# A change to a kernel

A Trainium2 kernel in raw Bass. Each change is traced through the code before it is run; then its result is given, and at the end why.

## The inputs

The reference program's inputs, by name, type and shape:

~~~text
x: float32 [4096, 128]
adj: float32 [4096, 4096]
L0_gnn_kernel: float32 [128, 128]
L0_gnn_bias: float32 [128]
L0_gnn_beta: float32 [4096]
L1_gnn_H_v: float32 [128, 1]
L2_gnn_W: float32 [128, 256]
L2_gnn_b: float32 [128]
L3_gnn_Wq: float32 [128, 128]
L3_gnn_bq: float32 [128]
L3_gnn_Wk: float32 [128, 128]
L3_gnn_bk: float32 [128]
L3_gnn_Wv: float32 [128, 128]
L3_gnn_bv: float32 [128]
L3_gnn_Ws: float32 [128, 128]
L3_gnn_bs: float32 [128]
L3_gnn_Wb: float32 [384, 1]
~~~

## The kernel

This version passes the check below. Parts that the changes do not touch are left out, as marked.

~~~python
from contextlib import ExitStack
import numpy as np
import concourse.bass as bass
from concourse import mybir
F32 = mybir.dt.float32
BF16 = mybir.dt.bfloat16
F16 = mybir.dt.float16
I32 = mybir.dt.int32
ALU = mybir.AluOpType
ACT = mybir.ActivationFunctionType
AX = mybir.AxisListType
P = 128
N = 4096
T = N // P
NB = 8
BW = N // NB
TB = BW // P
NQ = 4
MQ = T // NQ
SEEN = 2 * (NQ - 1)
H = 4
C = P // H
NC = N // P
QC = 4
QW = QC * P
# ... lines 26 to 32 stand in the diff
ZERO_ROW = NB * P * T * TB
FT = 8
GROUPS = T // FT
FIN_LINKS = 1 + 7 * GROUPS
EPS = 1e-5
NEG = -1e30
HIGH = 1e30
LOW = 0.1 * NEG
SCALE = float(np.float32(1.0) / np.float32(np.sqrt(C)))
def build(nc, x, adj_rows, k0, b0, beta, hv, w2, b2, wq, bq, wkvs, bkvs, wb, out, h1_table, h2_table, kv_table,
          adj_table, mask_table):
    ctx = ExitStack()
    with ctx:
        def sb(name, shape, dt=F32):
            return ctx.enter_context(nc.sbuf_tensor(name, shape, dt))
        def sem(name):
            return ctx.enter_context(nc.semaphore(name))
# ... lines 50 to 55 left out
        ident = sb("ident", [P, P])
# ... lines 57 to 77 left out
        work = sb("work", [P, 31240])
# ... lines 79 to 92 left out
        stage = sb("stage", [P, NBUF, QC], I32)
        node_flat = sb("node_flat", [P, FLAT * QC], I32)
# ... lines 95 to 105 left out
        step_at = sb("step_at", [P, STEPS])
        steps = sb("steps", [P, 1])
        stepsi = sb("stepsi", [P, 1], I32)
# ... lines 109 to 116 left out
        adj_flat = sb("adj_flat", [P, FLAT * QC], I32)
        pairs = sb("pairs", [P, 2 * NB + 1], I32)
        ring = work[:, 0:4 * 4096].rearrange("p (q m n) -> p q m n", q=NQ, m=MQ)
        selfterm = work[:, 16384:20480].rearrange("p (t f) -> p t f", t=T)
        degp = work[:, 20480:22528].rearrange("p (q n) -> p q n", q=NQ)
        half_sum = work[:, 16384:18432].rearrange("p (m n) -> p m n", m=MQ // 2)
        quarter_sum = work[:, 18432:19456].rearrange("p (m n) -> p m n", m=MQ // 4)
        hbeta = work[:, 19456:19968].rearrange("p (t f) -> p t f", t=TB)
        upd = work[:, 22528:23040].rearrange("p (t f) -> p t f", t=TB)
        inv = work[:, 23040:23044]
        ag = work[:, 30216:31240].rearrange("p (h c n) -> p h c n", h=4, c=HALF)
# ... lines 128 to 146 stand in the diff
        acc3 = work[:, 25344:29700].rearrange("p (t h c) -> p t h c", t=T + 1, h=H)
        fin = work[:, 8704:12800].rearrange("p (v t f) -> p v t f", v=4, t=FT)
        qT = work[:, 20480:24704]
# ... lines 150 to 157 stand in the diff
        flag_ready = sem("flag_ready")
        slot_seen = sem("slot_seen")
        place_done = sem("place_done")
        place_read = sem("place_read")
        coded_ready = sem("coded_ready")
        list_done = sem("list_done")
        list_out = sem("list_out")
        fold_done = sem("fold_done")
# ... lines 166 to 172 left out
        ag_all = sem("ag_all")
        padded = sem("padded")
        bounds_ready = sem("bounds_ready")
        staged = {k: sem(f"staged{k}") for k in range(4)}
        ag_full = [sem(f"ag_full{h}") for h in range(4)]
        ag_stored = [sem(f"ag_stored{h}") for h in range(4)]
        qv_ready = sem("qv_ready")
        qv_done = sem("qv_done")
# ... lines 181 to 188 stand in the diff
        mean_done = sem("mean_done")
        lgT_ready = sem("lgT_ready")
        lg_done = sem("lg_done")
        mx_ready = {k: sem(f"mx_ready{k}") for k in (1, 3)}
        e_ready = {k: sem(f"e_ready{k}") for k in (1, 3)}
        al_ready = {k: sem(f"al_ready{k}") for k in (1, 3)}
        eT_done = {k: sem(f"eT_done{k}") for k in (1, 3)}
        eT_out = {k: sem(f"eT_out{k}") for k in (1, 3)}
        eT_outd = sem("eT_outd")
# ... lines 198 to 200 left out
        cap_ready = sem("cap_ready")
        mk_ready = sem("mk_ready")
        mk_free = sem("mk_free")
        mk_stored = [sem(f"mk_stored{b}") for b in range(NBUF)]
# ... lines 205 to 209 left out
        oT_out = sem("oT_out")
        o_done = sem("o_done")
# ... lines 212 to 230 left out
        link_sum = sem("link_sum")
        slot_full = [sem(f"slot_full{q}") for q in range(NQ)]
        slot_used = [sem(f"slot_used{q}") for q in range(NQ)]
        slot_summed = [sem(f"slot_summed{q}") for q in range(NQ)]
        agg_done = sem("agg_done")
        agg_out = sem("agg_out")
        up_done = sem("up_done")
        up_used = sem("up_used")
# ... lines 239 to 245 stand in the diff
            primed += [mx_ready[k], e_ready[k], e_ready[k], al_ready[k], eT_done[k], eT_out[k]]
        link_ln = sem("link_ln")
        link_up = sem("link_up")
        link_m = sem("link_m")
        link_u = sem("link_u")
        NLD = 15
        def wait(eng, s, value):
            if isinstance(value, int) and value <= 0:
                return
            eng.wait_ge(s, value)
        def settle(eng):
            eng.nop(nofuse=True)
        def each_tile(eng, body, n=T):
            for b in range(TB):
                body(b, b)
            with eng.Fori(1, n // TB) as i:
                for b in range(TB):
                    body(TB * i + b, b)
        def overlapped(eng, head, tail, lead=1, n=T):
# ... lines 265 to 269 left out
            with eng.Fori(1, n // TB - 1) as i:
# ... lines 271 to 277 left out
        def rows_stored(eng, k, t, b):
            wait(eng, row_stored[b], 4 * T * (k - 1) + 4 * (t - b))
        def wide_row(v):
            return v.rearrange("p (a f) -> p a f", a=1).to_broadcast([P, FT, P])
        def turned_out(i):
            return 2 if i == 0 else 7 * i - 2
        def blended(i):
            return 11 + 7 * i if i < GROUPS - 1 else FIN_LINKS
        class Quad:
            def __init__(self, turn, b):
                self.turn, self.b, self.q = turn + b // NBUF, b % NBUF, NBUF * turn + b
# ... lines 289 to 304 stand in the diff
            def __init__(self, dve, s, per, turn=0):
                self.dve, self.s, self.per, self.base, self.n = dve, s, per, per * turn, 0
            def __call__(self, ins):
                self.n += 1
                assert self.n <= self.per
                ins.then_inc(self.s, 1)
                self.dve.wait_ge(self.s, self.base + self.n)
                settle(self.dve)
            def end(self):
                assert self.n == self.per, self.n
        @block.sync
        def _(sp):
# ... lines 317 to 357 left out
            def adj_read(eng, k, q):
                if k == 3:
                    eng.wait_ge(s_read, H * q + 1)
                else:
                    s, n = {1: (lgT_ready, 1), 2: (pv_done[2], 2)}[k]
                    eng.wait_ge(s, q + n)
            def load_adj(k):
                def load(g):
                    q, b = g.q, g.b
                    if k == 3:
                        t = quad_value(sp, quad_tile, q, T)
                        sp.dma_start(mk[:, b, :], mask_table[bass.ds(q * P, P), :]).then_inc(ac_full[k][b], 16)
                        sp.dma_start(qs[:, b, :], qT[:, bass.ds(t * P, P)]).then_inc(ac_full[k][b], 16)
                        return
                    sp.dma_start(ac[:, b, :, :], adj_table[bass.ds(q * P + P, P), :]
                                 .rearrange("p (c n) -> p c n", c=QC)).then_inc(ac_full[k][b], 16)
                def store_mask(g):
                    sp.wait_ge(mk_ready, g.q + 3)
                    settle(sp)
                    sp.dma_start(mask_table[bass.ds(g.q * P, P), :], mk[:, g.b, :]).then_inc(mk_stored[g.b], 16)
                def mask_stored(g):
                    sp.wait_ge(mk_stored[g.b], 16 * (g.turn + 1))
                    settle(sp)
                    sp.sem_inc(mk_free, 1)
                def step(g):
                    adj_read(sp, k, g.q)
                    load(g.ahead(NBUF - 1))
                    if k == 1:
                        store_mask(g)
                        mask_stored(g)
# ... lines 388 to 393 stand in the diff
                    for n in range(NBUF - 1):
                        sp.dma_start(mask_table[bass.ds((end.q + n) * P, P), :], mk[:, 0, :]).then_inc(mk_all, 16)
# ... lines 396 to 402 stand in the diff
            last = sp.value_load(pairs[0:1, 2 * NB:2 * NB + 1], min_val=1, max_val=QUADS // 2)
            for n in range(BEHIND):
                sp.dma_start(adj_table[bass.ds(last * (2 * P) + (n + 3) * P, P), :].rearrange("p (c n) -> p c n", c=QC),
                             zeros[:, :].rearrange("p (a n) -> p a n", a=1).to_broadcast([P, QC, P])).then_inc(pads, 16)
            store_rows(1)
            sp.wait_ge(tables_ready, 1)
            sp.wait_ge(pads, 16 * (5 + BEHIND))
# ... lines 410 to 417 left out
            for i in range(GROUPS):
                sp.wait_ge(link_e[3], blended(i))
                sp.dma_start(out[FT * P * i:FT * P * (i + 1), :].rearrange("(t p) f -> p t f", p=P),
                             x_sb[:, FT * i:FT * i + FT, :]).then_inc(fin_out, 16)
            sp.wait_ge(fin_out, 16 * GROUPS)
        @block.gpsimd
        def _(pool):
# ... lines 425 to 432 left out
            nc.gpsimd.iota(step_at[:, :], [[NBUF, STEPS]], 0, 0, True).then_inc(iotas, 1)
# ... lines 434 to 440 left out
            nc.gpsimd.memset(ident[:, :], 0.0).then_inc(cst, 1)
# ... lines 442 to 445 left out
            nc.gpsimd.affine_select(out=ident[:, :], in_=ident[:, :], compare_op=ALU.not_equal, fill=1.0,
# ... lines 447 to 461 left out
            def place_quad(i, n):
                nc.gpsimd.tensor_copy(stage[:, n, :], adj_flat[:, bass.ds(2 * QC * i + QC * n, QC)]).then_inc(staged[0], 1)
# ... lines 464 to 485 left out
            with pool.Fori(0, 2 * NB) as n:
                pool.wait_ge(list_read, 2 * n + 4)
                settle(pool)
                first = pool.value_load(pairs[0:1, bass.ds(n, 1)], min_val=0, max_val=QUADS // 2)
                end = pool.value_load(pairs[0:1, bass.ds(n + 1, 1)], min_val=1, max_val=QUADS // 2)
                with pool.Fori(first, end) as i:
                    gather_pair(i)
            last = pool.value_load(pairs[0:1, 2 * NB:2 * NB + 1], min_val=1, max_val=QUADS // 2)
            gather_pair(last)
            half_gathered(last + 1, 3)
            store_half(last, 3)
            for h in range(3):
                pool.wait_ge(ag_stored[h], 16 * last + 32)
                settle(pool)
            pool.wait_ge(ag_stored[3], 16 * last + 32)
            settle(pool)
            pool.sem_inc(ag_all, 1)
            def gather_nodes(k):
                rows, table = {1: (hg1, h1_table), 2: (hg2, h2_table), 3: (kvg, kv_table)}[k]
                def place_index(g):
                    nc.gpsimd.tensor_copy(stage[:, g.b, :], node_flat[:, bass.ds(QC * g.q, QC)]).then_inc(staged[k], 1)
                def gather(g):
                    q, b = g.q, g.b
                    pool.wait_ge(staged[k], q + 1)
                    settle(pool)
                    for c in range(QC):
# ... lines 512 to 519 stand in the diff
                    settle(pool)
                    gather(g.ahead(NBUF - 1))
                for b in range(NBUF):
                    place_index(Quad(0, b))
                pool.wait_ge(tables_ready, 1)
                for b in range(TB):
# ... lines 526 to 534 stand in the diff
            pool.wait_ge(pads, 16 * (5 + BEHIND))
            gather_nodes(1)
            gather_nodes(2)
            pool.wait_ge(link_e[2], T // FT)
            nc.gpsimd.memset(acc3, 0.0).then_inc(state_reset[3], 1)
            gather_nodes(3)
            pool.wait_ge(wb_ready, 1)
            pool.wait_ge(post_done[3], T)
            for i in range(GROUPS):
                rows = xr[:, FT * i:FT * i + FT, :]
                wait(pool, xz_ready, i - 1)
                nc.gpsimd.tensor_tensor(xw[:, i % 2, :, :], rows, wide_row(wb_bc[:, P:2 * P]), ALU.mult).then_inc(xw_ready, 1)
            for i in range(GROUPS):
                rows = slice(FT * i, FT * i + FT)
                nc.gpsimd.tensor_tensor(x_sb[:, rows, :], x_sb[:, rows, :], xr[:, rows, :], ALU.add).then_inc(xs_ready, 1)
            pool.wait_ge(xs_ready, GROUPS)
            for i in range(GROUPS):
                rows = slice(FT * i, FT * i + FT)
# ... lines 553 to 555 left out
        def _(act):
# ... lines 557 to 613 left out
            grown, nbest, alpha, part = (sm[:, 3 + NBUF * n:3 + NBUF * n + NBUF] for n in range(1, 5))
            def exps1(g):
# ... lines 616 to 619 left out
                nc.scalar.activation(alpha[:, b:b + 1], grown[:, b:b + 1], ACT.Exp).then_inc(al_ready[1], 1)
                nc.scalar.activation(e1[:, b % 2, :], ps[:, b % 2, :], ACT.Exp, bias=nbest[:, b:b + 1],
                                     accum_out=part[:, b:b + 1]).then_inc(e_ready[1], 1)
            def mask1(g):
                act.wait_ge(mk_free, g.q + 1)
                nc.scalar.activation(mk[:, g.b, :], ps[:, g.b % 2, :], ACT.Relu, bias=half_neg[:, 0:1],
                                     scale=-1.0).then_inc(mk_ready, 1)
            def turned1(g):
                act.wait_ge(eT_done[1], g.q + 2)
                act.wait_ge(pv_done[1], g.q + 2)
                nc.scalar.activation(eT[:, :, 0, :], ps[:, 3, :].rearrange("p (c n) -> p c n", c=QC),
                                     ACT.Copy).then_inc(eT_out[1], 1)
            def step1(g):
                turned1(g)
                exps1(g.ahead(1))
                mask1(g.ahead(1))
            use_exp()
            act.wait_ge(tables_ready, 1)
            exps1(Quad(0, 0))
            mask1(Quad(0, 0))
            each_quad(act, step1)
# ... lines 641 to 647 left out
            grown3, nbest3, alpha3, part3 = (sm[:, NBUF * H * (n + 1):NBUF * H * (n + 2)].rearrange("p (b h) -> p b h", b=NBUF)
# ... lines 649 to 660 left out
            def turned3(g, c):
                act.wait_ge(eT_done[3], QC * g.q + c + 2)
                act.wait_ge(pv_done[3], g.q + 2)
                nc.scalar.activation(eT[:, c, :, :], ps[:, 5, :].rearrange("p (h n) -> p h n", h=H),
                                     ACT.Copy).then_inc(eT_out[3], 1)
            def outputs3(g):
                act.wait_ge(pv_done[3], g.q + 3)
                act.wait_ge(o_done, g.q + 1)
                nc.scalar.activation(outT[:, :], ps[:, 7, 0:P], ACT.Copy).then_inc(oT_out, 1)
            def step3(g):
                turned3(g, 2)
                exps3(g.ahead(1), (1, 2, 3))
                rescale(g.ahead(1))
                outputs3(g)
                turned3(g.ahead(1), 0)
                keys(g.ahead(3))
                exps3(g.ahead(2), (0,))
            use_exp()
            keys(Quad(0, 0))
            keys(Quad(0, 1))
            exps3(Quad(0, 0), range(H))
            rescale(Quad(0, 0))
            turned3(Quad(0, 0), 0)
            keys(Quad(0, 2))
            exps3(Quad(0, 1), (0,))
            each_quad(act, step3)
            def row_sums(i):
                act.wait_ge(xw_ready, i + 1)
                for j in range(FT):
                    ins = nc.scalar.activation(xw[:, i % 2, j, :], xw[:, i % 2, j, :], ACT.Copy,
                                               accum_out=xz[:, FT * i + j:FT * i + j + 1])
                ins.then_inc(xz_ready, 1)
            def exps_of(i):
                zeds = zed3[:, FT * i:FT * i + FT]
# ... lines 695 to 702 left out
        def _(dve):
# ... lines 704 to 708 left out
            def moments(k, count):
                if count is not None:
# ... lines 711 to 716 left out
                link(nc.vector.tensor_tensor(d, d, d, ALU.mult))
                link(nc.vector.tensor_scalar(a, a, 1.0 / P, EPS, ALU.mult, ALU.add))
                link(nc.vector.scalar_tensor_tensor(v, d, 0.25, a, ALU.mult, ALU.add))
# ... lines 720 to 723 left out
                link(nc.vector.scalar_tensor_tensor(nmean[:, :], a, -0.5, rstd[:, :], ALU.mult, ALU.mult))
                link(nc.vector.tensor_copy(lnw[:, 1, :], rstd[:, :]))
                link.end()
                nc.vector.tensor_copy(lnw[:, 0, :], nmean[:, :]).then_inc(ln_ready, 1)
            def node_terms(k):
                def score(t, b):
                    dve.wait_ge(ht_ready[1], t + 1)
                    wait(dve, post_done[1], t)
                    nc.vector.tensor_tensor_reduce(out=junk, in0=h_t[:, b, 0:P], in1=hv_bc[:, :], scale=1.0,
                                                   scalar=0.0, op0=ALU.mult, op1=ALU.add,
                                                   accum_out=h_t[:, b, P:P + 1]).then_inc(post_done[1], 1)
                def products(t, b):
# ... lines 736 to 738 left out
                    if k == 2:
                        nc.vector.tensor_copy(kvrow[:, b, 0:P], ps[:, bank, P:2 * P])
                        ins = nc.vector.tensor_tensor(acc[:, t, :], ps[:, bank, 0:P], b2_bc[:, :], ALU.add)
# ... lines 742 to 752 left out
            def place(nb):
# ... lines 754 to 757 left out
                link(nc.vector.tensor_tensor_scan(flat(run), flat(gate), of_tile, 0.0, ALU.mult, ALU.add))
# ... lines 759 to 761 left out
                link(nc.vector.scalar_tensor_tensor(flat(pos), flat(flag), -2.0 * N, flat(pos), ALU.mult, ALU.add))
# ... lines 763 to 774 left out
                link(nc.vector.tensor_tensor_scan(ends4[:, :], ones[:, 0:TB], quads[:, :], last_end[:, 0:1],
                                                  ALU.mult, ALU.add))
                nc.vector.tensor_copy(ends[:, bass.ds(nb * TB + 1, TB)], ends4[:, :])
                link(nc.vector.tensor_copy(bounds[:, bass.ds(nb * TB + 1, TB)], ends4[:, :]))
                link(nc.vector.tensor_scalar(pairs[:, bass.ds(2 * nb + 1, 2)], bounds[:, bass.ds(nb * TB + 2, TB // 2, step=2)], 1,
                                             None, ALU.logical_shift_right))
                link.end()
            def code(nb, j):
# ... lines 783 to 790 left out
                nc.vector.tensor_tensor(coded[:, b, 0, :, :], coded[:, b, 1, :, :], iota_r[:, :]
                                        .rearrange("p (a m) -> p a m", a=1).to_broadcast([P, NC, T]), ALU.mult).then_inc(coded_ready, 1)
# ... lines 793 to 795 left out
            def lists(nb, j):
                n = nb * TB + j
                link = Link(dve, link_l, 1, n)
                begin = dve.value_load(bounds[0:1, bass.ds(n, 1)], min_val=0, max_val=QUADS - NP)
                place = bass.ds(QC * begin, NC)
# ... lines 801 to 804 left out
                nc.vector.scalar_tensor_tensor(idxf[:, 0, :], got, -0.5 * N, there, ALU.add, ALU.mult)
                link(nc.vector.scalar_tensor_tensor(idxf[:, 1, :], got, row0[:, bass.ds(n, 1)], there, ALU.add, ALU.mult))
                nc.vector.tensor_scalar(node_flat[:, place], idxf[:, 0, :], float(N), None, ALU.add)
                nc.vector.tensor_scalar(adj_flat[:, place], idxf[:, 1, :], float(TB), float(ZERO_ROW), ALU.mult,
                                        ALU.add).then_inc(list_read, 1)
                link.end()
            def number_quads():
# ... lines 812 to 817 left out
                link(nc.vector.tensor_tensor(qcmp[:, :, :], ends_in, qcmp[:, :, :], ALU.mult))
# ... lines 819 to 822 left out
                for n, (v, table) in enumerate(((tile, quad_tile), (first, quad_first))):
                    if n:
                        dve.wait_ge(qv_done, n)
                    for c in range(3):
                        ins = nc.vector.tensor_scalar(qdiag[:, c, :], ident[:, :], v[:, c:c + 1], None, ALU.mult)
# ... lines 828 to 830 left out
                link(nc.vector.tensor_scalar(cap[:, :], quad_first[:, :], LOW - HIGH, HIGH, ALU.mult, ALU.add))
                link(nc.vector.tensor_scalar(step_at[:, :], step_at[:, :], ends[:, T:T + 1], None, ALU.is_lt))
                link(nc.vector.tensor_reduce(steps[:, :], step_at[:, :], AX.X, ALU.add))
                link.end()
                nc.vector.tensor_copy(stepsi[:, :], steps[:, :]).then_inc(tables_ready, 1)
                dve.wait_ge(tables_ready, 1)
            def reduce_slot(nb, q):
# ... lines 838 to 847 left out
                link.end()
                nc.vector.tensor_tensor(degp[:, q, :], quarter_sum[:, 0, :], quarter_sum[:, 1, :],
                                        ALU.add).then_inc(slot_summed[q], 1)
            def update(nb):
# ... lines 852 to 858 left out
                for j in range(TB):
                    ins = nc.vector.scalar_tensor_tensor(upd[:, j, :], got[:, j, :], inv[:, j:j + 1],
                                                         x_sb[:, nb * TB + j, :], ALU.mult, ALU.add)
# ... lines 862 to 865 left out
                link.end()
                row_stats(1, nb)
            def block0(nb, last):
                for q in range(NQ):
                    reduce_slot(nb, q)
                    if last is not None:
                        if q == 0:
                            place(last)
                        else:
                            list_quarters(last, q - 1)
                        code(last, q)
                        if q > 1:
                            lists(last, q - 2)
# ... lines 879 to 882 left out
                if last is not None:
                    list_quarters(last, TB - 1)
                    lists(last, TB - 2)
                    lists(last, TB - 1)
# ... lines 887 to 896 left out
            link(nc.vector.tensor_tensor(halves, ident[:, 0:2 * NC], ident[:, 2 * NC:4 * NC], ALU.add))
            nc.vector.tensor_tensor(sel[:, :], halves[:, 0:NC], halves[:, NC:2 * NC], ALU.add)
            link(nc.vector.tensor_scalar(row0[:, :], row0[:, :], 0.5 * N * TB, 1.0 / TB, ALU.add, ALU.mult))
            link.end()
# ... lines 901 to 923 left out
            want = sm[:, 0:1]
            best, grown, nbest, alpha, part = (sm[:, 3 + NBUF * n:3 + NBUF * n + NBUF] for n in range(5))
            def logits(g):
                q, b = g.q, g.b
                adj_loaded(dve, 1, g)
                nodes_gathered(dve, 1, g)
                dve.wait_ge(lgT_ready, q + 1)
                wait(dve, lg_done, q)
                link = Link(dve, link_a, 1, q)
                link(nc.vector.tensor_scalar(neg, ac[:, b, :, :].rearrange("p c n -> p (c n)"), 0.0, NEG,
# ... lines 934 to 940 stand in the diff
                q, b = g.q, g.b
                old = best[:, (b - 1) % NBUF:(b - 1) % NBUF + 1]
                capped = cap[:, bass.ds(q, 1)]
                dve.wait_ge(lg_done, q + 2)
                link = Link(dve, link_m, 2, q)
                link(nc.vector.tensor_reduce(want, ps[:, b % 2, :], AX.X, ALU.max))
                link(nc.vector.scalar_tensor_tensor(best[:, b:b + 1], old, capped, want, ALU.min, ALU.max))
                link.end()
                nc.vector.scalar_tensor_tensor(grown[:, b:b + 1], old, capped, best[:, b:b + 1], ALU.min, ALU.subtract)
                nc.vector.tensor_scalar(nbest[:, b:b + 1], best[:, b:b + 1], -1.0, None, ALU.mult).then_inc(mx_ready[1], 1)
            def add_up(g):
                q, b = g.q, g.b
                t = quad_value(dve, quad_tile, q, T)
                total = totals[:, bass.ds(t, 1), :].rearrange("p t a -> p (t a)")
                dve.wait_ge(al_ready[1], q + 2)
                dve.wait_ge(e_ready[1], q + 3)
                settle(dve)
# ... lines 958 to 964 stand in the diff
            def finish1():
                link = Link(dve, link_e[1], 1 + GROUPS)
                def update(i):
                    for t in range(FT * i, FT * i + FT):
                        ins = nc.vector.scalar_tensor_tensor(x_sb[:, t, :], acc[:, t, :], rden[:, t, :], x_sb[:, t, :],
                                                             ALU.mult, ALU.add)
                    link(ins)
                link(nc.vector.reciprocal(rden[:, :, :], totals[:, 0:T, :]))
                for i in range(GROUPS):
                    update(i)
                    for t in range(FT * i, FT * i + FT):
                        ins = nc.vector.bn_stats(stats[:, t, :], x_sb[:, t, :])
# ... lines 977 to 984 stand in the diff
            dve.wait_ge(post_done[1], T + 1)
            nc.vector.memset(sm[:, 3:3 + NBUF], 0.0)
            nc.vector.memset(totals[:, :, :], 1.0)
            nc.vector.tensor_copy(acc, hmean.rearrange("p (a f) -> p a f", a=1)
                                  .to_broadcast([P, T + 1, P])).then_inc(state_reset[1], 1)
# ... lines 990 to 995 stand in the diff
            finish1()
            dve.wait_ge(stat_done2, 1)
            moments(2, None)
            node_terms(2)
            def step2(g):
                q, b = g.q, g.b
                t = quad_value(dve, quad_tile, q, T)
                dve.wait_ge(pv_done[2], q + 3)
                settle(dve)
                nc.vector.tensor_tensor(acc[:, t, :], acc[:, t, :], ps[:, b, 0:P], ALU.add).then_inc(pv_read[2], 1)
                dve.wait_ge(pv_read[2], q + 3)
                settle(dve)
            nc.vector.memset(acc[:, T:T + 1, :], 0.0).then_inc(state_reset[2], 1)
            dve.wait_ge(state_reset[2], 2)
            each_quad(dve, step2)
            with dve.Fori(0, T // FT) as i:
                link = Link(dve, link_e[2], 1, i)
                tiles = bass.ds(FT * i, FT)
                xs = x_sb[:, tiles, :]
                link(nc.vector.scalar_tensor_tensor(xs, acc[:, tiles, :], 0.0, xs, ALU.max, ALU.add))
                link.end()
                for j in range(FT):
                    ins = nc.vector.bn_stats(stats[:, FT * i + j, :], x_sb[:, FT * i + j, :])
                ins.then_inc(stat_done2, 1)
            dve.wait_ge(stat_done2, T // FT + 1)
            moments(3, None)
            node_terms(3)
            best3, grown3, nbest3, alpha3, part3, capped3 = (
                sm[:, NBUF * H * (n + 1):NBUF * H * (n + 2)].rearrange("p (b h) -> p b h", b=NBUF) for n in range(6))
            per_head = (lambda v, n: v.rearrange("p (h a) -> p h a", a=1).to_broadcast([P, H, n]))
            def scores(g):
# ... lines 1027 to 1033 stand in the diff
                    settle(dve)
                    nc.vector.tensor_tensor_reduce(out=e[:, b % 2, h, :], in0=ps[:, 1 + h, :], in1=mk[:, b, :], scale=1.0,
                                                   scalar=capped3[:, b, h:h + 1], op0=ALU.subtract, op1=ALU.max,
                                                   accum_out=best3[:, b, h:h + 1]).then_inc(s_read, 1)
            def maxima3(g):
                q, b = g.q, g.b
                dve.wait_ge(s_read, H * q + H + 1)
                settle(dve)
                nc.vector.tensor_tensor(grown3[:, b, :], capped3[:, b, :], best3[:, b, :], ALU.subtract)
                nc.vector.tensor_scalar(nbest3[:, b, :], best3[:, b, :], -SCALE, None, ALU.mult).then_inc(mx_ready[3], 1)
                nc.vector.tensor_scalar(capped3[:, (b + 1) % NBUF, :], best3[:, b, :], cap[:, bass.ds(q + 1, 1)], None,
                                        ALU.min).then_inc(cap_ready, 1)
            def turned3(g, c):
                dve.wait_ge(eT_done[3], QC * g.q + c + 2)
                dve.wait_ge(pv_done[3], g.q + 2)
                nc.vector.tensor_copy(eT[:, c, :, :], ps[:, 6, :].rearrange("p (h n) -> p h n", h=H)).then_inc(eT_outd, 1)
            def add_up3(g):
# ... lines 1051 to 1058 left out
                link(nc.vector.tensor_tensor(heads, heads, per_head(alpha3[:, b, :], C + 1), ALU.mult))
                link.end()
                nc.vector.tensor_tensor(total, total, part3[:, b, :], ALU.add)
                dve.wait_ge(o_done, q + 2)
# ... lines 1063 to 1067 left out
            def finish3():
# ... lines 1069 to 1071 left out
                def zeds(i):
                    return zed3[:, FT * i:FT * i + FT]
                def outputs(i):
                    tiles = slice(FT * i, FT * i + FT)
                    link(nc.vector.tensor_tensor(out_of(i).rearrange("p t (c h) -> p t h c", h=H),
                                                 acc3[:, tiles, :, 0:C],
                                                 rden3[:, tiles, :].rearrange("p t (h a) -> p t h a", a=1)
                                                 .to_broadcast([P, FT, H, C]), ALU.mult))
                    link(nc.vector.tensor_tensor(prodw, out_of(i), wide_row(wb_bc[:, 0:P]), ALU.mult))
                    link(nc.vector.tensor_reduce(zeds(i), prodw, AX.X, ALU.add))
                    dve.wait_ge(xz_ready, i + 1)
                    nc.vector.tensor_tensor(zeds(i), zeds(i), xz[:, FT * i:FT * i + FT], ALU.add).then_inc(z_ready, 1)
                def blend(i):
                    tiles = slice(FT * i, FT * i + FT)
# ... lines 1086 to 1089 left out
                    link(nc.vector.tensor_tensor(out_of(i), xr[:, tiles, :], zeds(i).rearrange("p (t a) -> p t a", a=1)
                                                 .to_broadcast([P, FT, P]), ALU.mult))
# ... lines 1092 to 1098 left out
                link.end()
            def step3(g):
                turned3(g, 3)
                scores(g.ahead(2))
                maxima3(g.ahead(2))
                turned3(g.ahead(1), 1)
                add_up3(g)
            nc.vector.tensor_tensor(wb_bc[:, 0:P], wb_bc[:, 0:P], wb_bc[:, 2 * P:3 * P], ALU.add)
            nc.vector.tensor_tensor(wb_bc[:, P:2 * P], wb_bc[:, P:2 * P], wb_bc[:, 2 * P:3 * P],
                                    ALU.subtract).then_inc(wb_ready, 1)
            nc.vector.memset(sm[:, NBUF * H:2 * NBUF * H], 0.0)
            dve.wait_ge(state_reset[3], 2)
            nc.vector.memset(acc3[:, :, :, C:C + 1], 1.0).then_inc(state_reset[3], 1)
# ... lines 1112 to 1122 stand in the diff
        @block.tensor
        def _(pe):
            mm = nc.tensor.matmul
            pe.wait_ge(cst, 5)
            pe.wait_ge(iotas, 12)
            pe.wait_ge(ld, 16 * NLD)
            def project(k):
                def add_rows(t, b):
                    pe.wait_ge(ht_ready[1], t + 1)
                    mm(ps[:, 6, 0:P], ones[:, :], h_t[:, b, 0:P], start=isinstance(t, int) and t == 0,
                       stop=False).then_inc(mean_done, 1)
                def turn(t, b):
                    pe.wait_ge(ht_ready[k], t + 1)
                    wait(pe, hT_ready, T * (k - 2) + t - 1)
                    nc.tensor.transpose(ps[:, b % 2, 0:P], h_t[:, b, 0:P], ident[:, :]).then_inc(tr_done, 1)
                def multiply(t, b):
# ... lines 1139 to 1141 left out
                    if k == 2:
                        ins = mm(ps[:, bank, 0:2 * P], rows, w2_sb[:, :, :].rearrange("p a o -> p (a o)"), start=True, stop=True)
                    else:
                        wait(pe, q_out, t - 1)
                        mm(ps[:, bank, 0:3 * P], rows, wkvs_sb[:, :], start=True, stop=True)
                        ins = mm(ps[:, bank + 2, 0:P], wq_sb[:, :], rows, start=True, stop=True)
# ... lines 1148 to 1150 left out
                else:
                    overlapped(pe, turn, multiply)
            def places(nb):
# ... lines 1154 to 1156 left out
                mm(ps[:, 5, 128:256], tri[:, :], flags, start=True, stop=True)
                mm(ps[:, 5, 256:384], ones_b[:, :], flags, start=True, stop=True).then_inc(place_done, 1)
            def a_list(nb, j):
# ... lines 1160 to 1162 left out
                for m in range(T):
                    g = m % 4
                    ins = mm(ps[NC * g:NC * g + NC, 7 if j % 2 else 3, 0:P], coded[:, j % 2, 0, :, m], onehot[:, j % 2, :, m],
                             start=(m < 4), stop=(m >= T - 4))
                ins.then_inc(list_done, 1)
            def fold(nb, j):
                pe.wait_ge(list_out, nb * TB + j + 1)
                mm(ps[:, 7 if j % 2 else 3, P:P + NC], quarters[:, j % 2, :], sel[:, :], start=True, stop=True).then_inc(fold_done, 1)
            def block0(nb, last):
                pe.wait_ge(agg_out, 1 + nb)
                if last is not None:
                    places(last)
                for q in range(NQ):
                    pe.wait_ge(slot_full[q], 16 * (nb + 1))
                    for m in range(MQ):
                        ins = mm(ps[:, 0, :], h_sb[:, q * MQ + m, :], ring[:, q, m, :],
# ... lines 1179 to 1181 left out
                    else:
                        pe.wait_ge(hbeta_ready, nb + 1)
                        for j in range(TB):
                            ins = mm(ps[:, 0, j * P:(j + 1) * P], hbeta[:, j, :], ident[:, :], start=False, stop=(j == TB - 1))
                        ins.then_inc(agg_done, 1)
                    if last is not None:
                        if q:
                            fold(last, q - 1)
                        if q < NQ - 1:
                            a_list(last, q)
                for q in range(NQ):
                    pe.wait_ge(slot_summed[q], nb + 1)
                for j in range(TB):
                    for q in range(NQ):
                        ins = mm(ps[:, 6, j:j + 1], degp[:, q, j * P:(j + 1) * P], ones[:, 0:1],
                                 start=(q == 0), stop=(q == NQ - 1))
                ins.then_inc(deg_done, 1)
                if last is not None:
                    a_list(last, NQ - 1)
                pe.wait_ge(up_used, 1 + nb)
                pe.wait_ge(agg_out, nb + 2)
                for j in range(TB):
                    ins = mm(ps[:, 1, j * P:(j + 1) * P], aggT[:, j * P:(j + 1) * P], k0_sb[:, :], start=True, stop=True)
                ins.then_inc(up_done, 1)
                if last is not None:
                    fold(last, NQ - 1)
# ... lines 1208 to 1218 left out
            mm(ps[:, 6, 0:P], zeros[:, :], ident[:, :], start=False, stop=True).then_inc(mean_done, 1)
            for n in range(2):
                pe.wait_ge(qv_ready, n + 1)
                if n:
                    pe.wait_ge(link_q, 7)
                mm(ps[:, 1, 0:3 * P], ones[:, :], qdiag[:, :, :].rearrange("p c n -> p (c n)"), start=True,
                   stop=True).then_inc(qv_done, 1)
            pe.wait_ge(tables_ready, 1)
            def logits(g):
                q, b = g.q, g.b
# ... lines 1229 to 1235 stand in the diff
                pe.wait_ge(e_ready[1], q + 3)
                pe.wait_ge(eT_out[1], q + 1)
                for c in range(QC):
                    ins = nc.tensor.transpose(ps[:, 3, c * P:(c + 1) * P], e1[:, b % 2, c * P:(c + 1) * P], ident[:, :])
                ins.then_inc(eT_done[1], 1)
                logits(g.ahead(1))
                pe.wait_ge(eT_out[1], q + 2)
# ... lines 1243 to 1249 stand in the diff
            project(2)
            pe.wait_ge(post_done[2], T)
            def neighbours(g):
                q, b = g.q, g.b
                adj_loaded(pe, 2, g)
                nodes_gathered(pe, 2, g)
                pe.wait_ge(pv_read[2], q + 1)
                for c in range(QC):
                    ins = mm(ps[:, b, 0:P], ac[:, b, c, :], hg2[:, b, c, :], start=(c == 0), stop=(c == QC - 1))
                ins.then_inc(pv_done[2], 1)
            def step2(g):
                neighbours(g.ahead(1))
            neighbours(Quad(0, 0))
            each_quad(pe, step2)
            project(3)
# ... lines 1265 to 1278 stand in the diff
                    rows = slice(C * h, C * h + C)
                    mm(ps[:, 1 + h, :], qs[rows, b, :], kT[rows, :], start=True, stop=True).then_inc(s_done, 1)
            def turn_exps(g, chunks):
                q, b = g.q, g.b
                pe.wait_ge(e_ready[3], H * q + H + 2)
                for c in chunks:
                    pe.wait_ge(eT_outd if c % 2 else eT_out[3], 2 * q + c // 2 + 1)
                    for h in range(H):
                        ins = nc.tensor.transpose(ps[:, 5 + c % 2, h * P:(h + 1) * P], e[:, b % 2, h, c * P:(c + 1) * P],
                                                  ident[:, :])
                    ins.then_inc(eT_done[3], 1)
            def values(g):
                q, b = g.q, g.b
                pe.wait_ge(pv_read[3], q + 2)
                for c in range(QC):
                    pe.wait_ge(eT_outd if c % 2 else eT_out[3], 2 * q + c // 2 + 2)
                    for h in range(H):
                        ins = mm(ps[C * h:C * h + C, 7, 0:P], kvg[:, b, c, P + C * h:P + C * h + C], eT[:, c, h, :],
                                 start=(c == 0), stop=(c == QC - 1))
                ins.then_inc(pv_done[3], 1)
            def turn_outputs(g):
                pe.wait_ge(oT_out, g.q + 2)
                pe.wait_ge(pv_read[3], g.q + 2)
                nc.tensor.transpose(ps[:, 7, P:2 * P], outT[:, :], ident[:, :]).then_inc(o_done, 1)
            def step3(g):
                turn_exps(g, (2, 3))
                scores(g.ahead(2))
                values(g)
# ... lines 1307 to 1318 stand in the diff
    i = {n: np.asarray(v) for n, v in inputs.items()}
    blocks = i["adj"].reshape(NB, TB, P, T, P).transpose(0, 4, 3, 1, 2).reshape(ZERO_ROW, P)
    blocks = np.concatenate([blocks, np.zeros((P, P), blocks.dtype)])
    arrays = {
        "x": i["x"], "adj_rows": blocks,
        "k0": i["L0_gnn_kernel"], "b0": i["L0_gnn_bias"], "beta": i["L0_gnn_beta"],
        "hv": i["L1_gnn_H_v"], "w2": np.ascontiguousarray(i["L2_gnn_W"].T), "b2": i["L2_gnn_b"],
# ... lines 1326 to 1342 left out
~~~

## The check

Each version is built for the chip and then run in the instruction-level simulator with its race detector on. The run must end, and the outputs must be finite and agree with the reference within bounds. A version can fail by a data race, a semaphore race, a deadlock, NaN or inf, wrong values, a read of memory that it has not written, or a refusal by the build. The simulator fills memory that was never written with NaN and refuses most reads of bytes that still belong to an earlier tile.

## Change 1, to the kernel above

~~~diff
--- before.py
+++ after.py
@@ -26,7 +26,7 @@
 HALF = QC // 2
 NP = N // QW
 QUADS = T * NP
-NBUF = 4
+NBUF = 6
 STEPS = -(-QUADS // NBUF)
 BEHIND = 2 * (NBUF - 1)
 FLAT = QUADS + 2 * NBUF
@@ -128,19 +128,20 @@
         onehot = work[:, 23048:27144].bitcast(F16).rearrange("p (b s m) -> p b s m", b=2, s=P)
         coded = work[:, 27144:29192].bitcast(F16).rearrange("p (b v c m) -> p b v c m", b=2, v=2, c=NC)
         quarters = work[:, 29192:29448].rearrange("p (b s) -> p b s", b=2)
-        ac = work[:, 0:2048].rearrange("p (b c n) -> p b c n", b=NBUF, c=QC)
-        hg1 = work[:, 2048:4112].rearrange("p (b c f) -> p b c f", b=NBUF, c=QC)
-        hg2 = work[:, 2048:4096].rearrange("p (b c f) -> p b c f", b=NBUF, c=QC)
-        kvg = work[:, 2048:6144].rearrange("p (b c f) -> p b c f", b=NBUF, c=QC)
-        neg = work[:, 6144:6656]
-        lgT = work[:, 6656:8704].rearrange("p (b c n) -> p b c n", b=NBUF, c=QC)
+        ac = work[:, 0:3072].rearrange("p (b c n) -> p b c n", b=NBUF, c=QC)
+        hg1 = work[:, 3072:6168].rearrange("p (b c f) -> p b c f", b=NBUF, c=QC)
+        hg2 = work[:, 3072:6144].rearrange("p (b c f) -> p b c f", b=NBUF, c=QC)
+        kvg = work[:, 0:6144].rearrange("p (b c f) -> p b c f", b=NBUF, c=QC)
+        neg = work[:, 6168:6680]
+        lgT = work[:, 6680:7704].rearrange("p (b c n) -> p b c n", b=2, c=QC)
         e = work[:, 8704:12800].rearrange("p (b h m) -> p b h m", b=2, h=H)
         e1 = e[:, :, 0, :]
         eT = work[:, 12800:14848].rearrange("p (c h n) -> p c h n", c=QC, h=H)
         kT = work[:, 14848:15360]
-        outT, hmean, sm = (work[:, 15360 + P * n:15360 + P * n + P] for n in range(3))
-        qs = work[:, 16384:16896].rearrange("p (b n) -> p b n", b=NBUF)
-        mk = work[:, 16896:17920].bitcast(BF16).rearrange("p (b n) -> p b n", b=NBUF)
+        outT, hmean = (work[:, 15360 + P * n:15360 + P * n + P] for n in range(2))
+        sm = work[:, 15616:16384]
+        qs = work[:, 16384:17152].rearrange("p (b n) -> p b n", b=NBUF)
+        mk = work[:, 17152:18688].bitcast(BF16).rearrange("p (b n) -> p b n", b=NBUF)
         junk = work[:, 24704:24832]
         kvrow = work[:, 6656:7680].rearrange("p (b f) -> p b f", b=TB)
         acc = work[:, 25344:29568].rearrange("p (t f) -> p t f", t=T + 1)
@@ -150,8 +151,8 @@
         xr = h_sb
         rden3 = work[:, 29700:29700 + H * T].rearrange("p (t h) -> p t h", h=H)
         zed3, xz = (work[:, 29956 + T * n:29956 + T * (n + 1)] for n in range(2))
-        xw = work[:, 18432:20480].rearrange("p (b t f) -> p b t f", b=2, t=FT)
-        prodw = work[:, 6656:7680].rearrange("p (t f) -> p t f", t=FT)
+        xw = work[:, 6144:8192].rearrange("p (b t f) -> p b t f", b=2, t=FT)
+        prodw = work[:, 18688:19712].rearrange("p (t f) -> p t f", t=FT)
         ps = ctx.enter_context(nc.psum_tensor("ps", [P, 8, 512], F32))
         ld = sem("ld")
         iotas = sem("iotas")
@@ -181,8 +182,9 @@
         tables_ready = sem("tables_ready")
         row_stored = [sem(f"row_stored{b}") for b in range(TB)]
         q_out = sem("q_out")
-        ac_full = {k: [sem(f"ac_full{k}_{b}") for b in range(NBUF)] for k in (1, 2, 3)}
-        hg_full = {k: [sem(f"hg_full{k}_{b}") for b in range(NBUF)] for k in (1, 2, 3)}
+        ac_full = {k: [sem(f"ac_full{k}_{b}") for b in range(NBUF)] for k in (1, 2)}
+        hg_full = {k: [sem(f"hg_full{k}_{b}") for b in range(NBUF)] for k in (1, 2)}
+        ac_full[3], hg_full[3] = ac_full[1], hg_full[1]
         link_a = sem("link_a")
         link_e = {k: sem(f"link_e{k}") for k in (1, 2, 3)}
         state_reset = {k: sem(f"state_reset{k}") for k in (1, 2, 3)}
@@ -239,7 +241,7 @@
         deg_done = sem("deg_done")
         primed = [flag_ready, flag_ready, slot_seen, agg_out, up_used, up_done, deg_done, place_read,
                   list_read, list_read, list_done, list_done, kT_done, kT_out, s_done, s_read,
-                  oT_out, o_done, lgT_ready, lg_done, cap_ready, eT_outd, mk_ready, mk_ready, mk_free, mk_free, mk_free, mk_free]
+                  oT_out, o_done, lgT_ready, lg_done, cap_ready, eT_outd, mk_ready, mk_ready] + [mk_free] * NBUF
         for k in (1, 2, 3):
             primed += [pv_done[k], pv_done[k], pv_read[k], pv_read[k], state_reset[k]]
         for k in (1, 3):
@@ -289,16 +291,22 @@
             def ahead(self, n):
                 turn = self.turn + (self.b + n) // NBUF if (self.b + n) // NBUF else self.turn
                 return Quad(turn, (self.b + n) % NBUF)
-        def each_quad(eng, body):
-            last = eng.value_load(stepsi[0:1, 0:1], min_val=1, max_val=STEPS)
+        def turns_of(eng):
+            return eng.value_load(stepsi[0:1, 0:1], min_val=1, max_val=STEPS)
+        def each_quad(eng, body, last=None):
+            last = turns_of(eng) if last is None else last
             with eng.Fori(0, last) as i:
                 for b in range(NBUF):
                     body(Quad(i, b))
             return last
-        def adj_loaded(eng, k, g):
-            eng.wait_ge(ac_full[k][g.b], (32 if k == 3 else 16) * (g.turn + 1))
-        def nodes_gathered(eng, k, g):
-            eng.wait_ge(hg_full[k][g.b], 16 * QC * (g.turn + 1))
+        def loads_of_layer_1(g, turns):
+            return turns + (1 if g.b < NBUF - 1 else 0)
+        def adj_loaded(eng, k, g, turns=None):
+            done = 16 * loads_of_layer_1(g, turns) if k == 3 else 0
+            eng.wait_ge(ac_full[k][g.b], (32 if k == 3 else 16) * (g.turn + 1) + done)
+        def nodes_gathered(eng, k, g, turns=None):
+            done = 16 * QC * loads_of_layer_1(g, turns) if k == 3 else 0
+            eng.wait_ge(hg_full[k][g.b], 16 * QC * (g.turn + 1) + done)
         def quad_value(eng, table, q, most):
             return eng.value_load(table[0:1, bass.ds(q, 1)], min_val=0, max_val=most)
         class Link:
@@ -388,6 +396,7 @@
                 for b in range(NBUF - 1):
                     load(Quad(0, b))
                 steps = each_quad(sp, step)
+                turns = steps
                 if k == 1:
                     end = Quad(steps, 0)
                     sp.wait_ge(mk_ready, end.q + 3)
@@ -396,7 +405,7 @@
                     sp.wait_ge(mk_all, 16 * (NBUF - 1))
                     settle(sp)
                 for b in range(NBUF - 1):
-                    adj_loaded(sp, k, Quad(steps, b))
+                    adj_loaded(sp, k, Quad(steps, b), turns)
                     settle(sp)
             sp.wait_ge(list_read, T + 2)
             settle(sp)
@@ -512,8 +521,9 @@
                         nc.gpsimd.indirect_dma_start(
                             out=rows[:, b, c, :], out_offset=None, in_=table,
                             in_offset=bass.IndirectOffsetOnAxis(ap=stage[:, b, c:c + 1], axis=0)).then_inc(hg_full[k][b], 16)
+                turns = turns_of(pool)
                 def step(g):
-                    nodes_gathered(pool, k, g)
+                    nodes_gathered(pool, k, g, turns)
                     settle(pool)
                     place_index(g.ahead(NBUF))
                     pool.wait_ge(pv_done[k], g.q + 2)
@@ -526,9 +536,9 @@
                     pool.wait_ge(row_stored[b], 4 * T * k)
                 for b in range(NBUF - 1):
                     gather(Quad(0, b))
-                steps = each_quad(pool, step)
+                steps = each_quad(pool, step, turns)
                 for b in range(NBUF - 1):
-                    nodes_gathered(pool, k, Quad(steps, b))
+                    nodes_gathered(pool, k, Quad(steps, b), turns)
                     settle(pool)
                 pool.wait_ge(staged[k], Quad(steps, NBUF).q)
                 settle(pool)
@@ -934,7 +944,7 @@
                                              ALU.is_equal, ALU.mult))
                 link.end()
                 for c in range(QC):
-                    ins = nc.vector.scalar_tensor_tensor(lgT[:, b, c, :], ac[:, b, c, :], hg1[:, b, c, P:P + 1],
+                    ins = nc.vector.scalar_tensor_tensor(lgT[:, b % 2, c, :], ac[:, b, c, :], hg1[:, b, c, P:P + 1],
                                                          neg[:, c * P:(c + 1) * P], ALU.mult, ALU.add)
                 ins.then_inc(lgT_ready, 1)
             def maxima(g):
@@ -958,7 +968,7 @@
                 nc.vector.scalar_tensor_tensor(total, total, alpha[:, b:b + 1], part[:, b:b + 1], ALU.mult, ALU.add)
                 dve.wait_ge(pv_done[1], q + 3)
                 settle(dve)
-                nc.vector.scalar_tensor_tensor(acc[:, t, :], acc[:, t, :], alpha[:, b:b + 1], ps[:, 4 + b, 0:P], ALU.mult,
+                nc.vector.scalar_tensor_tensor(acc[:, t, :], acc[:, t, :], alpha[:, b:b + 1], ps[:, 4 + b % 4, 0:P], ALU.mult,
                                                ALU.add).then_inc(pv_read[1], 1)
                 dve.wait_ge(pv_read[1], q + 3)
                 settle(dve)
@@ -977,8 +987,8 @@
                 ins.then_inc(stat_done2, 1)
                 link.end()
             def step1(g):
-                logits(g.ahead(1))
                 maxima(g.ahead(1))
+                logits(g.ahead(2))
                 add_up(g)
             dve.wait_ge(mean_done, T + 1)
             nc.vector.tensor_scalar(hmean, ps[:, 6, 0:P], 1.0 / N, None, ALU.mult).then_inc(post_done[1], 1)
@@ -990,6 +1000,7 @@
             dve.wait_ge(state_reset[1], 2)
             logits(Quad(0, 0))
             maxima(Quad(0, 0))
+            logits(Quad(0, 1))
             end = Quad(each_quad(dve, step1), 0)
             dve.wait_ge(e_ready[1], end.q + 3)
             settle(dve)
@@ -1027,7 +1038,7 @@
                 q, b = g.q, g.b
                 if not isinstance(q, int):
                     dve.wait_ge(eT_done[3], QC * q - QC + 1)
-                adj_loaded(dve, 3, g)
+                adj_loaded(dve, 3, g, turns3)
                 dve.wait_ge(cap_ready, q + 2)
                 for h in range(H):
                     dve.wait_ge(s_done, H * q + h + 2)
@@ -1112,11 +1123,12 @@
             dve.wait_ge(state_reset[3], 3)
             nc.vector.tensor_scalar(capped3[:, 0, :], best3[:, NBUF - 1, :], cap[:, 0:1], None, ALU.min).then_inc(cap_ready, 1)
             nc.vector.memset(qT[:, T * P:(T + 1) * P], 0.0).then_inc(post_done[3], 1)
+            turns3 = turns_of(dve)
             for b in range(2):
                 scores(Quad(0, b))
                 maxima3(Quad(0, b))
             turned3(Quad(0, 0), 1)
-            end = Quad(each_quad(dve, step3), 0)
+            end = Quad(each_quad(dve, step3, turns3), 0)
             dve.wait_ge(e_ready[3], H * end.q + H + 3)
             settle(dve)
             finish3()
@@ -1229,7 +1241,7 @@
                 pe.wait_ge(lgT_ready, q + 2)
                 pe.wait_ge(mk_ready, q + 1)
                 for c in range(QC):
-                    ins = nc.tensor.transpose(ps[:, b % 2, c * P:(c + 1) * P], lgT[:, b, c, :], ident[:, :])
+                    ins = nc.tensor.transpose(ps[:, b % 2, c * P:(c + 1) * P], lgT[:, b % 2, c, :], ident[:, :])
                 ins.then_inc(lg_done, 1)
             def step1(g):
                 q, b = g.q, g.b
@@ -1243,7 +1255,7 @@
                 pe.wait_ge(pv_read[1], q + 1)
                 nodes_gathered(pe, 1, g)
                 for c in range(QC):
-                    ins = mm(ps[:, 4 + b, 0:P], eT[:, c, 0, :], hg1[:, b, c, 0:P], start=(c == 0), stop=(c == QC - 1))
+                    ins = mm(ps[:, 4 + b % 4, 0:P], eT[:, c, 0, :], hg1[:, b, c, 0:P], start=(c == 0), stop=(c == QC - 1))
                 ins.then_inc(pv_done[1], 1)
             logits(Quad(0, 0))
             each_quad(pe, step1)
@@ -1265,14 +1277,14 @@
             pe.wait_ge(post_done[3], T)
             def turn_rows(g):
                 q, b = g.q, g.b
-                nodes_gathered(pe, 3, g)
+                nodes_gathered(pe, 3, g, turns3)
                 pe.wait_ge(kT_out, q + 1)
                 for c in range(QC):
                     ins = nc.tensor.transpose(ps[:, 0, c * P:(c + 1) * P], kvg[:, b, c, 0:P], ident[:, :])
                 ins.then_inc(kT_done, 1)
             def scores(g):
                 q, b = g.q, g.b
-                adj_loaded(pe, 3, g)
+                adj_loaded(pe, 3, g, turns3)
                 pe.wait_ge(kT_out, q + 2)
                 pe.wait_ge(s_read, H * q + 1)
                 for h in range(H):
@@ -1307,12 +1319,13 @@
                 turn_exps(g.ahead(1), (0, 1))
                 turn_rows(g.ahead(3))
                 turn_outputs(g)
+            turns3 = turns_of(pe)
             for b in range(2):
                 turn_rows(Quad(0, b))
                 scores(Quad(0, b))
             turn_rows(Quad(0, 2))
             turn_exps(Quad(0, 0), (0, 1))
-            each_quad(pe, step3)
+            each_quad(pe, step3, turns3)
 def kernel(**inputs):
     import concourse.bacc as bacc
     from concourse.bass_utils import run_bass_kernel_spmd
~~~

### Trace

1. Hunks in order.
   - `NBUF` 4→6; `STEPS` 64→43, `BEHIND` 6→10, `FLAT` 264→268.
   - The `work` views `ac`, `hg1`, `hg2`, `kvg`, `neg`, `lgT`, `sm`, `qs` and `mk` move or resize; `lgT` has 2 slots. `xw` and `prodw` move.
   - `ac_full[3]` and `hg_full[3]` become the layer-1 semaphores. `mk_free` is primed `NBUF` times.
   - `turns_of` is split out of `each_quad`; `adj_loaded` and `nodes_gathered` take `turns` and add the layer-1 count when k is 3.
   - SP, Pool, DVE and PE pass `turns`. In `gather_nodes`, `turns = turns_of(pool)` stands before `def step`.
   - DVE: `lgT` index b % 2, bank `4 + b % 4`, `step1` reordered with `logits` two ahead. PE: the matching indices.

2. Sizes. `ac` 6·4·128 = 3072; `hg1` 6·4·129 = 3096, ending at 6168; `kvg` 6·4·256 = 6144; `neg` 512, ending at 6680; `lgT` 2·4·128 = 1024, ending at 7704. `sm` holds 768 columns and layer 3 uses 6·24 = 144. `qs` is 768; `mk` is 3072 bf16 = 1536 words, ending at 18688; `prodw` is 1024, ending at 19712; `xw` is 2048, ending at 8192. Every view fits its range. `FLAT` and `stage` grow by tens of bytes.

3. Does `kvg` over 0:6144 hit live `ac` or `hg2`? Pool gathers for k = 3 only after `pool.wait_ge(row_stored[b], 4 * T * k)`. Those stores need layer-3 products, which PE issues after all `neighbours`, and matmuls complete in program order. SP's end loop waits for its in-flight `ac` loads; where SP then stores rows is in left-out lines, so that link is not fully visible. The printed part shows no fault.

4. `xw` at 6144:8192 covers `kvrow` (6656:7680). Pool writes `xw` after `gather_nodes(3)`, hence after the `row_stored` waits for k = 3, when the `kvrow` stores are complete. `prodw` at 18688 covers `quarter_sum` and `hbeta`, both layer-0 buffers. `mk` reaches into `quarter_sum`, but ACT waits `tables_ready` before `mask1`, after DVE's layer 0. These are ordered.

5. Shared counts. In layer 1, slots 0..4 get one initial load plus one per turn, because `g.ahead(5)` from b = 1..5 reaches slots 0..4 of the next turn; slot 5 gets only one per turn. `turns + (1 if g.b < NBUF - 1 else 0)` is that count. With turns 43, slot 0 has 16·44 = 704 on `ac_full` and 64·44 = 2816 on `hg_full`; layer 3 adds 32 or 64 per load. Layer-3 loads begin after layer 1 has been drained on SP and Pool, so an early wait cannot be met by late increments.

6. `mk_free`: `mask1` of q waits q + 1. Six are primed, so q − 5 stores must be done, quads 0..q−6, exactly the old user of the slot. SP waits each store before the increment. Closed by `sp.wait_ge(mk_stored[g.b], 16 * (g.turn + 1))`.

7. `lgT` with two slots: DVE `logits(q)` waits `lg_done` ≥ q with one primed, so PE has finished quad q − 2. Since 6 is even, b % 2 equals q % 2. No overwrite.

8. Can the reordered `step1` deadlock? DVE step q: `maxima(q+1)` needs `lg_done` ≥ q+3, PE's `logits(q+1)`, issued in PE step q before its value matmuls. That needs `lgT_ready` ≥ q+3, given by DVE's `logits(q+1)` a step earlier, or by the added `logits(Quad(0, 1))` at q = 0. `logits(q+2)` needs loads from SP and Pool step q − 3, which wait for older quads only. At the end, quads `steps*6` and `steps*6+1` are among the five extra loads. No cycle.

9. Banks `4 + b % 4`: quads 0..7 use 4,5,6,7,4,5,4,5. Reuse at distance 2 (4 and 6): PE waits `pv_read[1]` ≥ q + 1 with two primed, so quads 0..q−2 are read. Safe. Layer 2 takes banks 0..5 under the same wait; neighbours in time use different banks.

10. Paddings: the last adjacency load for e quads is at most quad e + 9, row block e + 10; ten pads from 2·last + 3 with 2·last ≥ e − 1 reach e + 11. `place_index` reaches quad 263 of 268.

11. `turns_of` reads `stepsi[0:1, 0:1]`. The writer is DVE: `nc.vector.tensor_copy(stepsi[:, :], steps[:, :]).then_inc(tables_ready, 1)`. DVE and PE call `turns_of` in layer 3, after earlier `tables_ready` waits. What about Pool? In `gather_nodes` the order is now `turns = turns_of(pool)`, then `place_index` six times, and only then `pool.wait_ge(tables_ready, 1)`. Before the change the load sat inside `each_quad`, after that wait.

12. Does an earlier Pool wait cover it for k = 1? The waits printed before it are `list_read` up to 2·15 + 4 = 34, the `ag_stored` waits and `pool.wait_ge(pads, 16 * (5 + BEHIND))`.
   - `list_read` reaches 34 at DVE's last `lists`; `number_quads` then counts through `ends` and PE's `qv_done` rounds.
   - `ag_stored` counts gathered adjacency stores, which follow the lists.
   - SP issues the `BEHIND` pads after `sp.wait_ge(list_read, T + 2)` and before `sp.wait_ge(tables_ready, 1)`. The other five pads are in left-out lines; no printed line ties them to `stepsi`.

13. So neither a semaphore nor program order puts DVE's write before Pool's load. The Trainium skill states that the engines run in parallel and synchronize only through semaphores. The later `tables_ready` wait comes after the value is already in the register. For k = 2 and 3 the write is long past; only the first call is exposed. If Pool arrives first it reads never-written bytes as the trip count; if DVE arrives first the number is right, but the pair is still unordered.

14. Weighing: sizes, counts, slot reuse and the new step order close. The one fault is the `stepsi` load hoisted above Pool's `tables_ready` wait. The unordered pair exists on every schedule, while a read of unwritten memory needs Pool to win. The forecast is a data race on `stepsi` between DVE's `tensor_copy` and Pool's `value_load`, with the remaining doubt in the unseen sources of the five earlier pads.

Verdict before the run: it fails with a data race (chance of passing: 13 in 100).

### Result

The version read memory that it had not written, or went out of bounds.

~~~text
RuntimeError: Attempt to read data for sbuf tensor stepsi (id: 63) accessed memory that's uninitialized
~~~

## Trying a fix

Steps 11 to 13 found this: the uninitialized `stepsi` of the message is read by `turns = turns_of(pool)`. A repair must load it after Pool's `tables_ready` wait; the place just before `each_quad`, behind the gathers' `settle(pool)`, restores the former order.

~~~diff
--- before.py
+++ after.py
@@ -522,5 +522,4 @@
                             out=rows[:, b, c, :], out_offset=None, in_=table,
                             in_offset=bass.IndirectOffsetOnAxis(ap=stage[:, b, c:c + 1], axis=0)).then_inc(hg_full[k][b], 16)
-                turns = turns_of(pool)
                 def step(g):
                     nodes_gathered(pool, k, g, turns)
@@ -537,4 +536,5 @@
                 for b in range(NBUF - 1):
                     gather(Quad(0, b))
+                turns = turns_of(pool)
                 steps = each_quad(pool, step, turns)
                 for b in range(NBUF - 1):
~~~

Pool now loads `stepsi` only after `tables_ready` has counted DVE's write, and no call of `step` needs `turns` before `each_quad`. The patch changes no count and no space. The remaining risk is a second fault that the early stop hid: the shared layer-1 and layer-3 counts, the moved views, or a table size in left-out lines. The printed parts of these close, so a pass is more likely than not. Chance of passing: 73 in 100.

The patched version passed the check.

The run confirms that moving this one load is enough in the simulator; the patched version was not run on a chip. The patch cures the fault, adds no wait and gives up no part of the change. DVE and PE already call `turns_of` behind `tables_ready`, so the printed code shows no other place to mend. The moved views and shared counts passed only together; no run tested one hunk alone.

## Why change 1 failed

The rule comes from the code and the Trainium skill's architecture overview: engines run in parallel and synchronize only through semaphores. A value that DVE computes may be loaded by Pool only behind a wait that covers the write. Before the change, the load inside `each_quad` had that protection from `pool.wait_ge(tables_ready, 1)`. On a chip (not run) Pool could take a stale word as its trip count and its wait values, so harm is real.

The trace in hindsight. Steps 11 to 13 found the cause. Step 14 went wrong: it ranked the unordered pair first because it "exists on every schedule, while a read of unwritten memory needs Pool to win". It did not check which engine was likely to win.

The printed order points to Pool, although the lines that call `add_rows` and `number_quads` are left out. `number_quads` needs `qv_done`, and PE reaches that loop only after the `mean_done` matmul, hence after every `add_rows` wait on `ht_ready[1]`. Pool's printed waits, on `list_read`, `ag_stored` and `pads`, are not shown to ask for any of this. Step 12 mentioned the `qv_done` rounds but did not set them against Pool's waits. If Pool loads first, the uninitialized read stops the run before DVE's write could complete a racing pair. Step 13 had already stated that branch, and step 14 discounted it.

The counts of steps 1, 5, 9 and 10 hold on recounting: 43 turns, 704 and 2816, the bank reuse at distance 2, and the highest `place_index` quad of 263 against 268.

To carry over. When a load of a computed value is hoisted out of a helper, check that it still follows a wait, direct or through another engine, that covers the write. If it does not, compare what each engine must pass first: a reader likely to arrive before the only write meets unwritten memory, not a reported race.
